# A change to a kernel

A Trainium2 kernel in raw Bass. Each change is traced through the code before it is run; then its result is given, and at the end why.

## The inputs

From the reference program:

~~~python
kernel_name = 'mk_gnn_ffn_d1_gnn_r8_ab3d14'
~~~

The reference program's inputs, by name, type and shape:

~~~text
x: float32 [12500, 256]
src: int32 [212500]
dst: int32 [212500]
L0_gnn_W: float32 [256, 256]
L0_gnn_att_src: float32 [4, 64]
L0_gnn_att_dst: float32 [4, 64]
L0_gnn_bias: float32 [256]
L0_gnn_ln_gamma: float32 [256]
L0_gnn_ln_beta: float32 [256]
L0_ffn_Wr: float32 [256, 8]
L0_ffn_br: float32 [8]
L0_ffn_W1: float32 [8, 256, 512]
L0_ffn_b1: float32 [8, 512]
L0_ffn_W2: float32 [8, 512, 256]
L0_ffn_b2: float32 [8, 256]
L0_ffn_gamma: float32 [256]
L0_ffn_beta: float32 [256]
~~~

## The kernel

This version passes the check below. Parts that the changes do not touch are left out, as marked.

~~~python
from contextlib import ExitStack
import math
import concourse.bass as bass
from concourse import mybir
F32 = mybir.dt.float32
BF16 = mybir.dt.bfloat16
I16 = mybir.dt.int16
I32 = mybir.dt.int32
U32 = mybir.dt.uint32
ALU = mybir.AluOpType
ACT = mybir.ActivationFunctionType
X = mybir.AxisListType.X
P = 128
TILES = 14
EARLY = 10
ACT_TILES = 4
CHUNK = TILES * P
GATHERS = TILES - 1
# ... lines 19 to 24 stand in the diff
PAIR_RING = 4
TOP16 = (1 << 15) - 1
NEG_SLOPE, LN_EPS, DEN_EPS = 0.2, 1e-5, 1e-16
ROOT_SEED = 1597463007.0
BIG = 1e30
CAPACITY_FACTOR = 1.25
GROUP = 512
def sure_rounds(chunks):
    return ((chunks | RING - 1) - 3) // RING
def sizes(N, E):
    chunks = -(-E // CHUNK)
    sure = sure_rounds(chunks)
    steps = chunks + N // P + 1
    steps = max(0, -(-(steps - 3 - sure * RING) // (RING * WALK))) * RING * WALK + sure * RING + 3
    blocks = -(-(N + P) // (2 * P)) * 2
    groups = -(-N // GROUP)
    return chunks, steps, blocks, groups
class At:
    def __init__(self, k, mul, off):
        self.k, self.mul, self.off = k, mul, off
    def number(self, lead=0):
        return self.k * self.mul + (self.off + lead)
    def slot(self, lead=0, ring=None):
        return (self.off + lead) % (ring or self.mul)
    def landed(self, dmas, lead=0, ring=None):
        ring = ring or self.mul
        return self.k * (16 * dmas * (self.mul // ring)) + 16 * dmas * ((self.off + lead) // ring + 1)
class Ticks:
    def __init__(self, sem, names, back):
        self.sem, self.names, self.back, self.at = sem, names.split(), back, 0
        assert len(set(self.names)) == len(self.names)
    def mark(self, name, ins):
        assert self.names[self.at % len(self.names)] == name, (name, self.names[self.at % len(self.names)])
        self.at += 1
        ins.then_inc(self.sem, 1)
    def value(self, name, at, lead=0):
        n = len(self.names)
        return at.k * (n * at.mul) + ((at.off + lead + self.back) * n + self.names.index(name) + 1)
    def wait(self, eng, name, at, lead=0):
        eng.wait_ge(self.sem, self.value(name, at, lead))
    def skip(self, eng, names, at):
        i = self.names.index(names[0])
        assert self.names[i:i + len(names)] == list(names) and self.at % len(self.names) == i
        eng.wait_ge(self.sem, self.value(names[0], at) - 1)
        eng.sem_inc(self.sem, len(names))
        self.at += len(names)
    def credit(self, eng, ahead=(), rounds=0):
        full = self.back - (rounds or bool(ahead))
        self.at = self.names.index(ahead[0]) if ahead else 0
        eng.sem_inc(self.sem, len(self.names) * full + self.at)
    def rest(self, eng, ahead, then=None):
        n, a = self.names.index(then[0]) if then else len(self.names), self.at
        assert self.names[a - len(ahead):a] == list(ahead)
        if a < n:
            eng.wait_ge(self.sem, len(self.names) * (self.back - 1) + a)
            eng.sem_inc(self.sem, n - a)
        self.at = n if then else 0
def build(nc, x, src_t, dst, W, att_src, att_dst, g_bias, g_gamma, g_beta, Wr, br, W1, b1, W2, b2,
          f_gamma, f_beta, out, N, E):
    D = x.shape[1]
    H, C = att_src.shape
    NE, _, F = W1.shape
    KD, KF = D // P, F // P
    chunks, STEPS, BLOCKS, GROUPS = sizes(N, E)
    SURE = sure_rounds(chunks)
    HC1 = H * (C + 1)
    ONE, AS, AD = HC1, HC1 + 1, HC1 + 1 + H
    TW = AD + H
    R5 = 1 + H
    SR = R5 * TILES
    SHIFT, HAS = HC1, HC1 + H
    AW = HAS + 1
    SCHED = 256
    assert N + 2 * P <= TOP16
    assert STEPS + 8 <= SCHED and SR <= P and D == H * C
    QB = GROUP // P
    PAIRS = BLOCKS // 2
# ... lines 102 to 107 stand in the diff
    with ExitStack() as ctx:
        def sb(name, shape, dt=F32):
            return ctx.enter_context(nc.sbuf_tensor(name, shape, dt))
        def sem(name):
            return ctx.enter_context(nc.semaphore(name))
        bank = [ctx.enter_context(nc.psum_tensor(f"bank{i}", [P, 512], F32)) for i in range(8)]
        table = nc.dram_tensor("table", [BLOCKS * P, TW], F32, kind="Internal").ap()
        dst16 = nc.dram_tensor("dst16", [chunks * CHUNK], I16, kind="Internal").ap()
        x_src = nc.dram_tensor("x_src", [chunks * P, D], F32, kind="Internal").ap()
        x_mid = nc.dram_tensor("x_mid", [XO_ROWS, D], F32, kind="Internal").ap()
# ... lines 118 to 122 left out
        zeros = sb("zeros", [P, D])
        g_aff = sb("g_aff", [P, 3, D])
        f_aff = sb("f_aff", [P, 2, D])
# ... lines 126 to 138 left out
        step_tab = sb("step_tab", [1, 2, SCHED], I32)
        w_tab = sb("w_tab", [P, SCHED])
        tot_i = sb("tot_i", [1, 2], I32)
        turn = sb("turn", [1, 5])
        idx = [sb(f"idx{i}", [P, TILES], I32) for i in range(RING)]
        dst_s = sb("dst_s", [SR, 2, P], I16)
        dst_b = sb("dst_b", [P, 2, CHUNK], I16)
        tab_w = sb("tab_w", [P, RING, TW])
        x_w = sb("x_w", [P, RING, D])
# ... lines 148 to 152 left out
        rows = sb("rows", [P, RING, TILES, TW])
# ... lines 154 to 159 left out
        sel = sb("sel", [P, RING])
        mask = sb("mask", [P, RING])
        newseg = sb("newseg", [SR, 2, P + 1])
# ... lines 163 to 173 left out
        adsh = sb("adsh", [P, RING, 2 * H])
# ... lines 175 to 180 left out
        acc = sb("acc", [P, AW])
        carry = sb("carry", [1, AW])
# ... lines 183 to 190 left out
        mpen = sb("mpen", [P, RING])
# ... lines 192 to 197 left out
        x_o = sb("x_o", [P, 2, D + 2])
# ... lines 199 to 215 left out
        flat_rows = rows[:, :, :, :].rearrange("p a t c -> p (a t c)")
        flat_oh = oh[:, :, :, :].rearrange("p a t n -> p (a t n)")
        def part(flat, at, *shape):
            names = "abcd"[:len(shape)]
            assert at + math.prod(shape) <= flat.shape[1]
# ... lines 221 to 224 left out
        row_out = part(flat_msg, n_in, PAIR_RING, 2, TW)
# ... lines 226 to 229 left out
        assert 2 * TILES * HC1 - 2 * QB * D >= max(TILES * HC1, 2 * KF * GROUP)
        slot_size, n_w = TILES * TW, 2 * KD * F
        EP = chunks * TILES
        wide = flat_rows[:, 0:EP].bitcast(I32)
        x_idx = flat_oh[:, 0:chunks * TILES].bitcast(I32)
# ... lines 235 to 240 stand in the diff
        w2_sb = part(flat_rows, slot_size + n_w, 2, KF, D)
        fo = part(flat_rows, slot_size + 2 * n_w, 2, QB, D)
        fxT = part(flat_rows, 3 * slot_size, 2, KD, GROUP)
        assert 3 * QB * D <= slot_size and slot_size + 2 * n_w + 2 * QB * D <= 3 * slot_size
        s_w = sem("s_w")
# ... lines 246 to 249 left out
        s_pad = sem("s_pad")
        s_sched = sem("s_sched")
        s_wide = sem("s_wide")
        s_narrow = sem("s_narrow")
        s_dst16 = sem("s_dst16")
        s_idx = [sem(f"s_idx{i}") for i in range(RING)]
        s_dst = [sem(f"s_dst{i}") for i in range(2)]
        s_rows = [sem(f"s_rows{i}") for i in range(RING)]
        s_win = [sem(f"s_win{i}") for i in range(RING)]
# ... lines 259 to 265 stand in the diff
        s_fw1 = [[sem(f"s_fw1_{i}_{half}") for half in range(2)] for i in range(2)]
        s_fb1 = sem("s_fb1")
        s_fw2 = sem("s_fw2")
        s_fx = [sem(f"s_fx{i}") for i in range(3)]
        s_stored = sem("s_stored")
        s_const = sem("s_const")
        s_pool = sem("s_pool")
# ... lines 273 to 275 left out
        s_nested = sem("s_nested")
        s_granted = sem("s_granted")
        s_dve_held = sem("s_dve_held")
        s_sp_held = sem("s_sp_held")
        s_turn = sem("s_turn")
# ... lines 281 to 284 left out
        dve2 = Ticks(sem("dve2"), """
            EDGE_V self_z ZE self_l LE SEL* D MASK* DMIN self_d LAST_HI* LAST_R* LAST_MID* MPEN* LAST_LO* st_m msg0 mv_m msg1 msg2 msg3 r_t msg4
            wcur^ r_sc newseg^ r_mn node^ r_d1 r_d pen^ NODE_V* RUNMAX^ NOHAS* LASTMAX^ MTILE* ohT0^ MNODE* AD* MAXSELF* ohT^ ZN*
# ... lines 288 to 290 left out
        act2 = Ticks(sem("act2"), """oh_b* we we_act carry msgs0 asrc^ msgs rexp acc carried oh* xrow xT wself selfm ln2 y2 lhs ln1 y1 xln xrstd""", 6)
        pe2 = Ticks(sem("pe2"), "nodemax* agg lT^ xrow xT lastT^ turned^ expand* carry half router", 6)
        fin = At(0, 1, 0)
# ... lines 294 to 329 left out
        pads = [(r, min(P, XO_ROWS - r)) for r in range(N, XO_ROWS, P)]
        block = ctx.enter_context(nc.Block())
        def row(v):
            return v.rearrange("(a d) -> a d", a=1)
        def head_cols(ap):
            return ap.rearrange("p (h c) -> p h c", h=H)
        def over(ap, n):
            return ap.unsqueeze(len(ap.shape)).to_broadcast([*ap.shape, n])
        def hold(eng, counted):
            eng.sem_inc(counted, 1)
        def four(k, step):
            for j in range(RING):
                step(At(k, RING, j + 1), -2, 5)
        def far_rounds(eng, total, step, long=False):
            with eng.If(total > SURE * RING + 3):
                with eng.Fori(SURE, (STEPS - 3) // RING, WALK) as far:
                    with eng.If(far * RING + 3 < total):
                        with nc.Fori(far, far + WALK, engines=[eng.engine], hint_back_edge=long) as k:
                            with eng.If(k * RING + 3 < total):
                                four(k, step)
                        hold(eng, s_nested)
        def walk(eng, total, step, long=False):
            for j in range(-4, 1):
                step(At(0, RING, j), -j, 5)
            with nc.Fori(0, SURE, engines=[eng.engine], hint_back_edge=long) as k:
                four(k, step)
            hold(eng, s_nested)
            far_rounds(eng, total, step, long)
        def among(lo, hi):
            return [lo <= lag <= hi for lag in (-2, -1, 0, 1, 2, 3, 4, 5)]
        def behind(total):
            return [At(total // RING, RING, j) for j in (1, 2, 3)]
# ... lines 362 to 377 stand in the diff
            eng.wait_ge(s_setup, N_SETUP)
            return eng.value_load(tot_i[0:1, 0:1], min_val=SURE * RING + 3, max_val=STEPS)
        @block.sync
        def _(sp):
            sp.dma_start(wx[:, :, 0:D], W.rearrange("(k p) n -> p k n", p=P)).then_inc(s_w, 16)
            def load_pair(at, lead):
                sp.dma_start(x_in[:, at.slot(lead), :, :],
                             x[bass.ds(at.number(lead) * PAIR, PAIR), :].rearrange("(p b) d -> p b d", b=2))\
                  .then_inc(s_x[at.slot(lead)], 16)
            for b in range(3):
                load_pair(At(0, PAIR_RING, 0), b)
            sp.wait_ge(s_setup, 1)
            sp.dma_start(first[:, 0:chunks],
                         dst[0:chunks * CHUNK].rearrange("(a c e) -> a c e", a=1, e=CHUNK)[:, :, 0],
                         allow_slow_non_contiguous=True).then_inc(s_sched, 16)
            for i, v in enumerate((g_bias, g_gamma, g_beta)):
# ... lines 394 to 401 stand in the diff
                sp.dma_start(table[bass.ds(at.number(lead) * PAIR, PAIR), :].rearrange("(p b) c -> p b c", b=2),
                             row_out[:, at.slot(lead), :, :]).then_inc(s_tab[at.slot(lead)], 16)
            def store_x(i):
                landed = sum(p.stop - p.start for p in x_parts[i % x_ring:i + 1:x_ring])
                sp.wait_ge(s_xrow[i % x_ring], 16 * landed)
                hold(sp, s_sp_held)
                sp.dma_start(*x_rows_out(x_parts[i])).then_inc(s_xsrc[i % x_ring], 16)
            def pair(at, more, stores=True):
                if more:
                    p1_pe.wait(sp, "T*", at, -2)
                    hold(sp, s_sp_held)
                    p1_dve.wait(sp, "stats*", at, -2)
                    hold(sp, s_sp_held)
                    load_pair(at, 3)
# ... lines 416 to 422 stand in the diff
                    pair(at, True)
            def load_edges(at):
                slot = at.slot(1)
                c = sp.value_load(step_tab[0:1, 1, bass.ds(at.number(5), 1)], min_val=0, max_val=chunks - 1)
                sp.dma_start(idx[slot][:, :], src_t[bass.ds(c * P, P), :]).then_inc(s_idx[slot], 16)
            def load_dst(slot, c):
                sp.dma_start(dst_s[:, slot, :], dst16.rearrange("(t o e) -> t o e", o=1, e=P)
                             [bass.ds(c * TILES, TILES), :, :].to_broadcast([TILES, R5, P])).then_inc(s_dst[slot], 16)
                sp.dma_start(dst_b[:, slot, :], dst16.rearrange("(a e) -> a e", e=CHUNK)
                             [bass.ds(c, 1), :].to_broadcast([P, CHUNK])).then_inc(s_dst[slot], 16)
            def load_window(at, lead):
                slot = at.slot(lead)
                w = sp.value_load(step_tab[0:1, 0, bass.ds(at.number(lead), 1)], min_val=0, max_val=N)
                sp.dma_start(tab_w[:, slot, :], table[bass.ds(w, P), :]).then_inc(s_win[slot], 16)
                sp.dma_start(x_w[:, slot, :], x[bass.ds(w, P), :]).then_inc(s_win[slot], 16)
            def load_x(slot, c):
                sp.dma_start(xe[:, slot, :], x_src[bass.ds(c * P, P), :]).then_inc(s_xe[slot], 16)
            def step(at, lo, hi):
                before, prev, own, ahead, far, to_row, to_turn, to_load = among(lo, hi)
                if to_load:
                    dve2.wait(sp, "xstat", at, -1)
                    hold(sp, s_sp_held)
                    pe2.wait(sp, "xT", at, -1)
                    hold(sp, s_sp_held)
                    load_x(at.slot(5, 2), sp.value_load(step_tab[0:1, 1, bass.ds(at.number(5), 1)],
                                                        min_val=0, max_val=chunks - 1))
                if ahead:
                    sp.wait_ge(s_rows[at.slot(1)], rows_landed(at, 1))
                    hold(sp, s_sp_held)
                    load_edges(at)
                if far:
                    dve2.wait(sp, "ohT^", at)
                    hold(sp, s_sp_held)
                    load_dst(at.slot(0, 2), sp.value_load(step_tab[0:1, 1, bass.ds(at.number(4), 1)],
                                                          min_val=0, max_val=chunks - 1))
                if prev:
                    sp.wait_ge(s_mid, at.k * (16 * RING) + 16 * (at.off + 1))
                    hold(sp, s_sp_held)
                if prev:
                    dve2.wait(sp, "xmid", at)
                    hold(sp, s_sp_held)
                    w = sp.value_load(step_tab[0:1, 0, bass.ds(at.number(-1), 1)], min_val=0, max_val=N)
                    sp.dma_start(x_mid[bass.ds(w, P), :], x_o[:, at.slot(-1, 2), 0:D]).then_inc(s_mid, 16)
                    if ahead:
                        load_window(at, 3)
            sp.sem_inc(s_mid, 32)
            for at in each_pair(0, PAIR_RING):
                pair(at, True, at.off > 0)
            pairs(PAIR_RING, 2 * PAIR_RING)
            sp.dma_start(wide, dst[0:P * EP].rearrange("(p e) -> p e", p=P)).then_inc(s_wide, 16)
            pairs(2 * PAIR_RING, SCHED_AT[1])
# ... lines 474 to 505 stand in the diff
                sp.dma_start(fx[:, at.slot(lead), :, :],
                             x_mid[bass.ds(at.number(lead) * GROUP, GROUP), :].rearrange("(q p) d -> p q d", p=P))\
                  .then_inc(s_fx[at.slot(lead)], 16)
            dve2.wait(sp, MSGS[-1], last, -2)
            hold(sp, s_sp_held)
            act2.wait(sp, "msgs", last, -2)
            hold(sp, s_sp_held)
            load_group(At(0, 3, 0), 0)
            load_group(At(0, 3, 0), 1)
            step(last, -2, 0)
            step(over_last, -2, -1)
            for slot in range(RING):
                for sem_, n in ((s_idx, (total + (RING - 1 + RING - 1 - slot)) // RING * 16),
                                (s_win, (total + (1 + RING - 1 - slot)) // RING * 32)):
                    sp.wait_ge(sem_[slot], n)
                    hold(sp, s_sp_held)
            for slot in range(2):
                sp.wait_ge(s_dst[slot], (total + (1 + 2 - slot)) // 2 * 32)
                hold(sp, s_sp_held)
                sp.wait_ge(s_xe[slot], (total + (RING - slot)) // 2 * 16)
                hold(sp, s_sp_held)
            sp.wait_ge(s_setup, N_PICKED)
            picked = [sp.value_load(top_ii[0:1, i:i + 1], min_val=0, max_val=NE - 1) for i in range(2)]
            for i, e in enumerate(picked):
# ... lines 530 to 535 left out
            for i, e in enumerate(picked):
                sp.dma_start(w2_sb[:, i, :, :],
                             W2[bass.ds(e, 1), :, :].rearrange("o (k p) f -> p (o k) f", p=P)).then_inc(s_fw2, 16)
                sp.dma_start(b2_sb[:, i, :], b2[bass.ds(e, 1), :].to_broadcast([P, D])).then_inc(s_fw2, 16)
            sp.wait_ge(s_mid, (total + 2) * 16)
            hold(sp, s_sp_held)
            sp3.credit(sp)
            with sp.Fori(0, (GROUPS - 1) // 6) as k:
                for j in range(6):
                    at3, at2 = At(k * 2, 3, j), At(k * 3, 2, j)
                    dve3.wait(sp, "out", at2, -1)
                    hold(sp, s_sp_held)
                    load_group(at3, 2)
                    dve3.wait(sp, "out", at2)
                    hold(sp, s_sp_held)
                    sp.dma_start(out[bass.ds(at2.number() * GROUP, GROUP), :].rearrange("(q p) d -> p q d", p=P),
                                 fo[:, at2.slot(), :, :]).then_inc(s_stored, 16)
                    sp.wait_ge(s_stored, at2.k * 32 + 16 * (j + 1))
                    hold(sp, s_sp_held)
                    sp3.skip(sp, ["stored"], at2)
            last = At(0, 2, GROUPS - 1)
            dve3.wait(sp, "out", last)
            hold(sp, s_sp_held)
            tail = [(r, min(P, N - r)) for r in range((GROUPS - 1) * GROUP, N, P)]
            for q, (r, n) in enumerate(tail):
# ... lines 561 to 564 left out
        @block.gpsimd
        def _(pool):
            pool.iota(iota_col[:, :], [[0, 1]], base=0, channel_multiplier=1,
                      allow_small_or_imprecise_dtypes=True).then_inc(s_const, 1)
            pool.memset(ones[:, :], 1.0).then_inc(s_const, 1)
            pool.memset(eps[:, :], LN_EPS).then_inc(s_const, 1)
            pool.memset(zeros[:, :], 0.0).then_inc(s_const, 1)
            pool.memset(ident[:, :], 0.0).then_inc(s_const, 1)
# ... lines 573 to 602 stand in the diff
                pool.wait_ge(s_tab[j], 16 * (len(range(j, PAIRS, PAIR_RING)) + 1))
            pool.wait_ge(s_dst16, 16)
            def gather(at, lo, hi, repeated=False, cell=0):
# ... lines 606 to 613 stand in the diff
                if not first_row:
                    act2.wait(pool, "msgs", at, -3)
                    hold(pool, s_granted)
                    dve2.wait(pool, MSGS[-1], at, -3)
                    hold(pool, s_granted)
                if repeated and cell == 0:
                    pool.wait_ge(s_turn, at.k * (2 * RING) + 2 * (at.off - SURE * RING))
                    hold(pool, s_granted)
                if not first_row:
                    pe2.wait(pool, "expand*", at, -3)
                if repeated:
                    pool.tensor_tensor(turn[:, cell:cell + 1], turn[:, 2:3], turn[:, 2:3], ALU.add).then_inc(s_turn, 1)
                for t in range(GATHERS):
                    if t == FIRST_ROW:
                        if not first_row:
                            pe2.wait(pool, "lT^", at, -2)
                        if repeated:
                            pool.tensor_tensor(turn[:, cell + 1:cell + 2], turn[:, 2:3], turn[:, 2:3], ALU.add).then_inc(s_turn, 1)
                    pool.indirect_dma_start(rows[:, slot, t, :], None, table,
                                            bass.IndirectOffsetOnAxis(ap=idx[slot][:, t:t + 1], axis=0),
                                            bounds_check=None, oob_is_err=False).then_inc(s_rows[slot], 16)
            for n in range(-4, SURE * RING + 1):
                gather(At(0, RING, n), -n if n < 1 else -2, 5)
            pool.sem_inc(s_turn, 2)
            far_rounds(pool, total, lambda at, lo, hi: gather(at, lo, hi, repeated=True))
            gather(behind(total)[0], -2, 1, repeated=True, cell=3)
        @block.tensor
        def _(pe):
            pe.wait_ge(s_const, 6)
            pe.wait_ge(s_w, 16)
            for k in range(KD):
                pe.matmul(psW[:, 0:D], ones[:, :], wx[:, k, 0:D], start=(k == 0), stop=(k == KD - 1))
            p1_pe.credit(pe, ahead=["T*"])
            def transpose_pair(at, lead):
                pe.wait_ge(s_x[at.slot(lead)], at.landed(1, lead))
                p1_dve.wait(pe, "xT*", at, lead - 3)
                for b in range(2):
                    for k in range(KD):
                        mm = pe.transpose(psX[(at.off + lead) % 2][:, b, k, :],
                                          x_in[:, at.slot(lead), b, k * P:(k + 1) * P], ident[:, :])
                p1_pe.mark("T*", mm)
            transpose_pair(At(0, PAIR_RING, 0), 0)
# ... lines 656 to 661 left out
            def pair(at, more):
# ... lines 663 to 667 left out
                for b in range(2):
                    p1_act.wait(pe, ("lg0", "lg1")[b], at, -2)
                    for k in range(KD):
                        mm = pe.matmul(psH[at.off % 2 * 2 + b], xT[:, at.off % 2, b, k, :], wx[:, k, :],
                                       start=(k == 0), stop=(k == KD - 1))
                    p1_pe.mark(("R0", "R1")[b], mm)
            def pairs(begin, end):
                with pe.Fori(begin // PAIR_RING, end // PAIR_RING) as k:
                    for j in range(PAIR_RING):
                        pair(At(k, PAIR_RING, j), True)
            pairs(0, SCHED_AT[0])
# ... lines 679 to 681 left out
            pairs(SCHED_AT[0], SCHED_AT[1])
# ... lines 683 to 688 left out
            pairs(SCHED_AT[1], PAIRS // PAIR_RING * PAIR_RING)
            for at in each_pair(PAIRS // PAIR_RING * PAIR_RING, PAIRS):
                pair(at, at.number() < PAIRS - 1)
            p1_act.wait(pe, "lg1", each_pair(PAIRS - 1, PAIRS)[0])
            pe.matmul(bank[7][0:1, 0:D], zeros[:, 0:1], zeros[:, :], start=True, stop=False, skip_group_check=True)
            pe.matmul(bank[7][0:1, D:D + 1], zeros[:, 0:1], zeros[:, 0:1], start=False, stop=False,
                      skip_group_check=True)
            pe.matmul(psC[:, 0:D], zeros[:, 0:1], zeros[:, :], start=True, stop=True)
            pe.matmul(psC[:, D:], zeros[:, 0:1], zeros[:, 0:AW - D], start=True, stop=True)
            pe2.credit(pe, rounds=4)
            total = steps_to_run(pe)
            def step(at, lo, hi):
                s, q = at.slot(0, 2), at.slot(-1, 2)
                before, prev, own, ahead, far, to_row, to_turn, to_load = among(lo, hi)
# ... lines 703 to 740 left out
                if to_turn:
                    pe.wait_ge(s_xe[at.slot(4, 2)], at.landed(1, 4, 2))
                    dve2.wait(pe, MSGS[-1], at)
                    act2.wait(pe, "carry", at)
# ... lines 745 to 769 left out
                if prev:
                    dve2.wait(pe, "merged3", at)
                    act2.wait(pe, "carry", at)
                    act2.wait(pe, "xT", at)
                    pe2.mark("carry", pe.matmul(psC, sel[:, at.slot(-1):at.slot(-1) + 1], acc[:, :], start=True, stop=True))
                else:
                    pe2.skip(pe, ["carry"], at)
                if own:
                    act2.wait(pe, "acc", at)
# ... lines 779 to 781 left out
                if prev:
                    act2.wait(pe, "lhs", at)
                    dve2.wait(pe, "mv_m", at)
                    pe2.mark("router", pe.matmul(psZ, m_lhs[:, s:s + 1], x_o[:, s, 0:D + 1], start=False, stop=False,
# ... lines 786 to 788 left out
            walk(pe, total, step)
            ahead_of_last, last, over_last = behind(total)
            step(ahead_of_last, -2, 1)
            step(last, -2, 0)
            step(over_last, -2, -1)
# ... lines 794 to 850 left out
            pe.matmul(psZ, m_lhs[:, 0:1], x_o[:, 0, 0:D + 1], start=False, stop=False, skip_group_check=True)
# ... lines 852 to 857 left out
            pe.wait_ge(s_fwr, 64)
# ... lines 859 to 861 left out
            transpose_rows(At(0, 2, 0), 0)
            pe3.rest(pe, ["xT"])
            pe.wait_ge(s_setup, N_TOP)
            pe.matmul(bank[5][:, 0:2], ones[0:1, :], rt[0:1, WTOP, 0:2], start=True, stop=True).then_inc(s_once, 1)
            pe.wait_ge(s_setup, N_TOP + 1)
            with pe.Fori(0, (GROUPS - 1) // 2) as k:
                for j in range(2):
                    group(At(k, 2, j))
# ... lines 870 to 878 stand in the diff
            for j in range(PAIR_RING):
                act.sem_inc(s_tab[j], 16)
            act.wait_ge(s_pool, 7)
            def pair_rstd(at, lead):
                s = at.slot(lead)
                p1_dve.wait(act, "mv*", at, lead - 1)
                p1_act.mark("ln*", act.activation(y1[:, s, :, 0], mv1[:, s, :, 1], ACT.Ln, bias=eps[:, 0:1]))
                p1_act.wait(act, "ln*", at, lead - 1)
                p1_act.mark("rstd*", act.activation(y1[:, s, :, 1], y1[:, s, :, 0], ACT.Exp, scale=-0.5))
            def pair(at, more):
# ... lines 889 to 891 left out
                for b in range(2):
                    ps, y = psH[at.off % 2 * 2 + b], y1[:, s, b, 1:2]
                    p1_pe.wait(act, ("R0", "R1")[b], at)
                    p1_act.mark(("row0", "row1")[b],
                                act.activation(head_cols(row_out[:, s, b, 0:HC1])[:, :, 0:C], head_cols(ps[:, 0:D]),
                                               ACT.Copy, scale=y))
                    p1_act.mark(("lg0", "lg1")[b],
                                act.activation(row_out[:, s, b, AS:TW], ps[:, D:D + 2 * H], ACT.Copy, scale=y))
                if more:
                    pair_rstd(at, 1)
            pair_rstd(At(0, PAIR_RING, 0), 0)
            p1_act.rest(act, ["ln*", "rstd*"])
            with act.Fori(0, PAIRS // PAIR_RING) as k:
                for j in range(PAIR_RING):
# ... lines 906 to 915 stand in the diff
                before, prev, own, ahead, far, to_row, to_turn, to_load = among(lo, hi)
                def copy_one_hots(to):
                    half = TILES // 2
                    for i in range(2):
                        ins = act.activation(to[:, i * half:(i + 1) * half, :],
                                             psO[i].rearrange("p (t n) -> p t n", n=P), ACT.Copy)
                    return ins
                def messages(tiles, name):
                    for t in tiles:
                        for h in range(H):
                            ins = act.activation(head_cols(msg[:, s, t, :])[:, h, :],
                                                 head_cols(rows[:, at.slot(), t, 0:HC1])[:, h, :], ACT.Copy,
# ... lines 928 to 942 left out
                if before:
                    pe2.wait(act, "carry", at, -1)
                    act2.mark("carry", act.activation(carry[:, :], psC, ACT.Copy))
                else:
                    act2.skip(act, ["carry"], at)
# ... lines 948 to 952 left out
                if far:
# ... lines 954 to 956 left out
                    act2.mark("asrc^", act.activation(asrc[:, :].rearrange("p (t r) -> p t r", r=R5),
                                                      rows[:, at.slot(2), :, ONE:AD], ACT.Copy))
# ... lines 959 to 964 left out
                if prev:
# ... lines 966 to 969 left out
                    pe2.wait(act, "carry", at, -1)
                    act2.mark("acc", act.activation(acc[:, 0:HC1], psA, ACT.Copy))
                    act2.wait(act, "rexp", at)
                    act2.wait(act, "carry", at)
                    for h in range(H):
                        ins = act.activation(head_cols(r_c[:, :])[:, h, :], head_cols(carry[:, 0:HC1])[:, h, :],
                                             ACT.Copy, scale=r_f[:, h:h + 1])
                    act2.mark("carried", ins)
                else:
                    act2.skip(act, ["rexp", "acc", "carried"], at)
# ... lines 980 to 984 left out
                if to_row:
                    row13 = rows[:, at.slot(3), GATHERS, :]
# ... lines 987 to 1011 left out
                if prev:
                    dve2.wait(act, "mv_m", at)
                    act2.mark("ln2", act.activation(ln2[:, 2:3], x_o[:, s, D + 1:D + 2], ACT.Ln, bias=eps[:, 0:1]))
# ... lines 1015 to 1018 left out
                    act2.mark("lhs", act.activation(m_lhs[:, s:s + 1], mask[:, at.slot(-2):at.slot(-2) + 1], ACT.Copy,
# ... lines 1020 to 1033 left out
            walk(act, total, step)
            ahead_of_last, last, over_last = behind(total)
            step(ahead_of_last, -2, 1)
            step(last, -2, 0)
            step(over_last, -2, -1)
            fin_dve.wait(act, "mv_m", fin)
            fin_act.mark("ln2", act.activation(ln2[:, 2:3], x_o[:, 0, D + 1:D + 2], ACT.Ln, bias=eps[:, 0:1]))
# ... lines 1041 to 1044 left out
            fin_act.mark("lhs", act.activation(m_lhs[:, 0:1], mask[:, 2:3], ACT.Copy, scale=ln2[:, 3:4]))
# ... lines 1046 to 1058 left out
            with act.Fori(0, (GROUPS - 1) // 2) as k:
                for j in range(2):
                    group(At(k, 2, j), GROUP)
            group(At(0, 2, GROUPS - 1), QL * P)
        @block.vector
        def _(dve):
# ... lines 1065 to 1069 left out
            def prepare(at, lead):
# ... lines 1071 to 1073 left out
                p1_dve.mark("xT*", dve.tensor_copy(xT[:, (at.off + lead) % 2, :, :, :], psX[(at.off + lead) % 2]))
# ... lines 1075 to 1080 left out
                hold(dve, s_dve_held)
                for b in range(2):
                    ins = dve.bn_aggr(mv1[:, s, b, :], st1[:, s, b, :])
                p1_dve.mark("mv*", ins)
            def prepare_next(p):
# ... lines 1086 to 1091 stand in the diff
                                   att[:, :, :].unsqueeze(1).to_broadcast([P, KD, 2, D]), ALU.mult))
            link(dve.tensor_reduce(wx[:, :, D:], w_att[:, :, :, :].rearrange("p k i (h c) -> p k (i h) c", h=H), X, ALU.add))
            assert done[0] == N_ATT
            prepare(At(0, PAIR_RING, 0), 0)
            p1_dve.rest(dve, ["xT*", "stats*", "mv*"])
            dve.wait_ge(s_once, 1)
            link(dve.scalar_tensor_tensor(out=wx[:, :, :], in0=psW.unsqueeze(1).to_broadcast([P, KD, D + 2 * H]),
                                          scalar=-1.0 / D, in1=wx[:, :, :], op0=ALU.mult, op1=ALU.add))
            assert done[0] == N_WX
# ... lines 1101 to 1112 left out
            link(dve.tensor_tensor_scan(lows[:, 1, 1:256], lows[:, 0, 0:255], zeros[0:1, 0:255], 0.0, ALU.add, ALU.add))
            prepare_next(6)
            link(dve.scalar_tensor_tensor(out=lows[:, 2, :], in0=lows[:, 1, :], scalar=-float(P), in1=first[:, 0:256],
                                          op0=ALU.mult, op1=ALU.add))
            prepare_next(7)
            link(dve.tensor_scalar(tot_i[:, 0:1], lows[:, 1, chunks:chunks + 1], 0.0, None, ALU.add))
            prepare_next(8)
            link(dve.tensor_scalar(tot_i[:, 0:1], tot_i[:, 0:1], RING - 1, None, ALU.bitwise_or))
            assert done[0] == N_LOWS
            for p in range(9, SCHED_AT[0] + 1):
# ... lines 1123 to 1125 left out
            for half in range(2):
                col, p = s_col[:, half, :], SCHED_AT[0] + 1 + half * 9
                link(dve.tensor_scalar(col[:, 0:1], iota_col[:, :], float(half * P), None, ALU.add))
                prepare_next(p)
                link(dve.tensor_scalar(s_cmp[:, 0:chunks], s_both[:, 0, 0:chunks], col[:, 0:1], None, ALU.is_le))
                prepare_next(p + 1)
                link(dve.tensor_reduce(col[:, 1:2], s_cmp[:, 0:chunks], X, ALU.add))
# ... lines 1133 to 1135 left out
                link(dve.tensor_scalar(s_cmp[:, 0:chunks + 1], s_both[:, 0, 0:chunks + 1], col[:, 0:1], 1e9,
                                       ALU.is_gt, ALU.mult))
                prepare_next(p + 4)
                link(dve.tensor_tensor(s_cmp[:, 0:chunks + 1], s_cmp[:, 0:chunks + 1],
                                       s_both[:, 1, 0:chunks + 1], ALU.add))
                prepare_next(p + 5)
                link(dve.tensor_reduce(col[:, 2:3], s_cmp[:, 0:chunks + 1], X, ALU.min))
                prepare_next(p + 6)
                link(dve.scalar_tensor_tensor(out=col[:, 3:4], in0=col[:, 0:1], scalar=float(P), in1=col[:, 2:3],
                                              op0=ALU.mult, op1=ALU.add))
                prepare_next(p + 7)
                link(dve.tensor_scalar(s_out[:, 0, half:half + 1], col[:, 3:4], float(N), None, ALU.min))
                prepare_next(p + 8)
            for i in range(2):
                for half in range(2):
# ... lines 1151 to 1156 stand in the diff
            link(dve.tensor_copy(step_tab[:, :, :], psS[0:1, :].rearrange("p (a s) -> p a s", a=2)))
            prepare_next(SCHED_AT[1] + 2)
            link(dve.tensor_copy(w_tab[:, :], psS[:, 0:SCHED]))
            prepare_next(SCHED_AT[1] + 3)
            assert done[0] == N_SETUP
            with dve.Fori(SCHED_AT[1] // PAIR_RING + 1, PAIRS // PAIR_RING) as k:
                for j in range(PAIR_RING):
                    prepare(At(k, PAIR_RING, j), 1)
            for p in range(PAIRS // PAIR_RING * PAIR_RING, PAIRS - 1):
                prepare_next(p)
            dve.wait_ge(s_aff, 48)
            total = steps_to_run(dve)
            link(dve.tensor_copy(ident_b[:, :], ident[:, :]))
            dve2.credit(dve, rounds=4)
            def step(at, lo, hi, beside=None):
                s, q = at.slot(0, 2), at.slot(-1, 2)
                s4, q4, n4 = at.slot(), at.slot(-1), at.slot(1)
                before, prev, own, ahead, far, to_row, to_turn, to_load = among(lo, hi)
# ... lines 1175 to 1194 left out
                def message(name):
                    t = 2 * MSGS.index(name)
                    mark(own, name, lambda: dve.tensor_tensor(
                        msg[:, s, t:t + 2, :].rearrange("p t (h c) -> p t h c", h=H),
                        rows[:, s4, t:t + 2, 0:HC1].rearrange("p t (h c) -> p t h c", h=H),
# ... lines 1200 to 1204 left out
                def row_variance():
                    done("xstat")
                    hold(dve, s_dve_held)
                    act2.wait(dve, "xln", at, -1)
                    hold(dve, s_dve_held)
                    mark(to_turn, "xvar", lambda: dve.bn_aggr(xmv[:, :], xst[:, :]))
                if lo > 2:
# ... lines 1212 to 1227 left out
                mark(own, "ZE", lambda: dve.tensor_tensor(ze[:, :, :], rows[:, s4, :, AS:AD], edge_v[:, :, 0:H], ALU.add))
# ... lines 1229 to 1234 left out
                pe2.wait(dve, "carry", at, -2)
# ... lines 1236 to 1239 left out
                mark(own, "D", lambda: dve.tensor_tensor(le[:, :, :], ze[:, :, :], edge_v[:, :, H:], ALU.subtract))
                act2.wait(dve, "lhs", at, -1)
                mark(ahead, "MASK*", lambda: dve.tensor_tensor(
                    mask[:, n4:n4 + 1], node[:, q:q + 1], wcur[:, q, 1:2], ALU.is_lt))
# ... lines 1244 to 1255 left out
                mark(ahead, "MPEN*", lambda: dve.tensor_scalar(mpen[:, n4:n4 + 1], mask[:, n4:n4 + 1], BIG, -BIG, ALU.mult, ALU.add))
                done("LAST_MID*")
                mark(ahead, "LAST_LO*", lambda: dve.tensor_tensor(part[2], last_r[:, :, :], part[1], ALU.subtract))
                mark(before, "st_m", lambda: dve.bn_stats(st2[:, :], x_o[:, s, 0:D]))
# ... lines 1260 to 1264 left out
                hold(dve, s_dve_held)
                mark(before, "mv_m", lambda: dve.bn_aggr(x_o[:, s, D:D + 2], st2[:, :]))
                for name in MSGS[1:4]:
                    message(name)
                if prev:
                    act2.wait(dve, "carry", at)
                mark(prev, "r_t", lambda: dve.tensor_scalar(r_t[:, :], carry[:, HAS:HAS + 1], BIG, -BIG, ALU.mult, ALU.add))
                message(MSGS[4])
                mark(far, "wcur^", lambda: dve.tensor_copy(wcur[:, s, :], w_tab[:, bass.ds(at.number(2), 2)]))
# ... lines 1274 to 1321 left out
                if prev:
                    act2.wait(dve, "acc", at)
# ... lines 1324 to 1370 left out
                if prev:
                    dve.wait_ge(s_mid, at.k * (16 * RING) + 16 * at.off)
# ... lines 1373 to 1527 left out
def kernel(**inputs):
# ... lines 1529 to 1531 left out
    N, E = inputs["x"].shape[0], inputs["src"].shape[0]
    chunks, _, blocks, _ = sizes(N, E)
    padded = chunks * CHUNK
    host = {k: _np.ascontiguousarray(v) for k, v in inputs.items()}
    rows = _np.zeros(((blocks + ROWS_RING - 1) * P, host["x"].shape[1]), host["x"].dtype)
# ... lines 1537 to 1544 left out
    arrays.update((k, host[k]) for k in _WEIGHTS)
# ... lines 1546 to 1556 left out
~~~

## The check

Each version is built for the chip and then run in the instruction-level simulator with its race detector on. The run must end, and the outputs must be finite and agree with the reference within bounds. A version can fail by a data race, a semaphore race, a deadlock, NaN or inf, wrong values, a read of memory that it has not written, or a refusal by the build. The simulator fills memory that was never written with NaN and refuses most reads of bytes that still belong to an earlier tile.

## Change 1, to the kernel above

~~~diff
--- before.py
+++ after.py
@@ -19,6 +19,8 @@
 X_BATCH = 3
 X_LAG = 5
 X_SLOT = GATHERS // X_BATCH * X_BATCH
+X_FIRST = 9
+X_AHEAD = 8
 WALK = 5
 RING = 4
 ROWS_RING = 4
@@ -102,6 +104,8 @@
     PAIR = 2 * P
     LOADED = PAIRS // PAIR_RING * PAIR_RING + 3
     SCHED_AT = (3 * PAIR_RING, 9 * PAIR_RING, 11 * PAIR_RING)
+    IDX_AT = range(SCHED_AT[2], SCHED_AT[2] + RING + 1)
+    assert IDX_AT[-1] <= PAIRS // PAIR_RING * PAIR_RING
     assert PAIRS >= 12 * PAIR_RING and LOADED * 2 <= BLOCKS + ROWS_RING - 1
     QL = -(-(N - (GROUPS - 1) * GROUP) // P)
     XO_ROWS = (GROUPS + 1) * GROUP
@@ -235,6 +239,8 @@
         assert 2 * EP <= GATHERS * TW
         x_parts = [slice(i, min(i + X_BATCH, chunks)) for i in range(0, chunks, X_BATCH)]
         x_ring = X_SLOT * (RING - 1) // X_BATCH
+        slot_parts = X_SLOT // X_BATCH
+        x_turn = -len(x_parts) % x_ring
         narrow = flat_rows[:, EP:2 * EP].bitcast(I16)[:, 0:EP]
         fx = part(flat_rows, 0, 3, QB, D)
         w1_sb = part(flat_rows, slot_size, 2, KD, F)
@@ -259,7 +265,7 @@
         s_xidx = sem("s_xidx")
         s_xrow = [sem(f"s_xrow{i}") for i in range(x_ring)]
         s_xsrc = [sem(f"s_xsrc{i}") for i in range(x_ring)]
-        s_xdone = sem("s_xdone")
+        s_xrest = sem("s_xrest")
         s_xe = [sem(f"s_xe{i}") for i in range(2)]
         s_mid = sem("s_mid")
         s_fwr = sem("s_fwr")
@@ -362,16 +368,23 @@
         def each_pair(begin, end):
             return [At(p // PAIR_RING, PAIR_RING, p % PAIR_RING) for p in range(begin, end)]
         def pair_ahead(c):
-            return (c - 2) * PAIRS // chunks
+            return (c - X_AHEAD) * PAIRS // chunks
         def stage(c):
-            c %= x_ring * X_BATCH
+            c = (c + x_turn * X_BATCH) % (x_ring * X_BATCH)
             return (c // X_SLOT + 1) * slot_size + c % X_SLOT * D
+        def parts_of(slot):
+            return [len(x_parts) - x_ring + (slot - 1) * slot_parts + j for j in range(slot_parts)]
         def x_rows_out(part):
             return (x_src.rearrange("(q i) d -> q (i d)", i=chunks)[:, part.start * D:part.stop * D],
                     flat_rows[:, bass.ds(stage(part.start), (part.stop - part.start) * D)])
-        def stored_x(eng):
-            eng.wait_ge(s_xdone, 1)
-            hold(eng, s_nested)
+        def x_taken(eng):
+            for i in range(len(x_parts) - x_ring, len(x_parts)):
+                eng.wait_ge(s_xrow[i % x_ring], 16 * sum(p.stop - p.start for p in x_parts[i % x_ring::x_ring]))
+                hold(eng, s_nested)
+        def x_left(eng, parts):
+            for i in parts:
+                eng.wait_ge(s_xsrc[i % x_ring], 16 * (i // x_ring + 1))
+                hold(eng, s_nested)
         def rows_landed(at, lead):
             return at.landed(GATHERS, lead)
         def steps_to_run(eng):
@@ -394,8 +407,6 @@
                 sp.dma_start(g_aff[:, i, :], row(v).to_broadcast([P, D])).then_inc(s_aff, 16)
             sp.dma_start(wr_sb[:, :, :], Wr.rearrange("(k p) e -> p k e", p=P)).then_inc(s_fwr, 16)
             sp.dma_start(rt[:, 0, :], row(br)).then_inc(s_fwr, 16)
-            for i, v in enumerate((f_gamma, f_beta)):
-                sp.dma_start(f_aff[:, i, :], row(v).to_broadcast([P, D])).then_inc(s_fwr, 16)
             def store_pair(at, lead):
                 p1_act.wait(sp, "lg1", at, lead)
                 hold(sp, s_sp_held)
@@ -416,7 +427,7 @@
                 if stores:
                     store_pair(at, -1)
                 for i, p in enumerate(x_parts):
-                    if pair_ahead(p.stop - 1) + X_LAG == at.number():
+                    if max(pair_ahead(p.stop - 1), 0) + X_LAG == at.number():
                         store_x(i)
             def pairs(begin, end):
                 for at in each_pair(begin, end):
@@ -474,32 +485,41 @@
             sp.wait_ge(s_narrow, 1)
             hold(sp, s_sp_held)
             sp.dma_start(dst16[0:P * EP].rearrange("(p e) -> p e", p=P), narrow).then_inc(s_dst16, 16)
-            pairs(SCHED_AT[1], PAIRS // PAIR_RING * PAIR_RING)
+            pairs(SCHED_AT[1], IDX_AT[0])
             total = steps_to_run(sp)
             for j in range(RING):
+                pairs(IDX_AT[j], IDX_AT[j + 1])
                 c = sp.value_load(step_tab[0:1, 1, j:j + 1], min_val=0, max_val=chunks - 1)
                 sp.dma_start(idx[j][:, :], src_t[bass.ds(c * P, P), :]).then_inc(s_idx[j], 16)
+            pairs(IDX_AT[RING], PAIRS // PAIR_RING * PAIR_RING)
             for at in each_pair(PAIRS // PAIR_RING * PAIR_RING, PAIRS):
                 pair(at, False)
             store_pair(each_pair(PAIRS - 1, PAIRS)[0], 0)
+            for i, p in enumerate(x_parts):
+                if pair_ahead(p.stop - 1) + X_LAG >= PAIRS:
+                    store_x(i)
             sp.wait_ge(s_dst16, 16)
             hold(sp, s_sp_held)
             for j in range(2):
                 load_dst(j, sp.value_load(step_tab[0:1, 1, j:j + 1], min_val=0, max_val=chunks - 1))
+            x_left(sp, range(len(x_parts) - x_ring, len(x_parts)))
+            load_x(0, sp.value_load(step_tab[0:1, 1, 0:1], min_val=0, max_val=chunks - 1))
             for j in range(PAIR_RING):
                 sp.wait_ge(s_tab[j], 16 * (len(range(j, PAIRS, PAIR_RING)) + 1))
                 sp.wait_ge(s_x[j], 16 * len(range(j, LOADED, PAIR_RING)))
-            sp.wait_ge(s_pad, 16 * len(pads))
-            for j in range(RING):
-                load_window(At(0, RING, 0), j)
-            for i, p in enumerate(x_parts):
-                if pair_ahead(p.stop - 1) + X_LAG >= PAIRS:
-                    store_x(i)
-            for j in range(x_ring):
-                sp.wait_ge(s_xsrc[j], 16 * len(x_parts[j::x_ring]))
-            sp.sem_inc(s_xdone, 1)
-            load_x(0, sp.value_load(step_tab[0:1, 1, 0:1], min_val=0, max_val=chunks - 1))
-            walk(sp, total, step)
+            def loop_step(at, lo, hi):
+                step(at, lo, hi)
+                if lo >= 1:
+                    load_window(At(0, RING, 0), RING - lo)
+                if lo == 1:
+                    for i, v in enumerate((f_gamma, f_beta)):
+                        sp.dma_start(f_aff[:, i, :], row(v).to_broadcast([P, D])).then_inc(s_fwr, 16)
+                    for r, n in pads:
+                        sp.dma_start(x_mid[r:r + n, :], zeros[0:n, :]).then_inc(s_pad, 16)
+                if lo == 0:
+                    sp.wait_ge(s_pad, 16 * len(pads))
+                    hold(sp, s_sp_held)
+            walk(sp, total, loop_step)
             ahead_of_last, last, over_last = behind(total)
             step(ahead_of_last, -2, 0)
             def load_group(at, lead):
@@ -573,30 +593,22 @@
             pool.wait_ge(s_const, 5)
             pool.affine_select(out=ident[:, :], in_=ident[:, :], compare_op=ALU.not_equal, fill=1.0, base=0,
                                pattern=[[-1, P]], channel_multiplier=1).then_inc(s_const, 1)
-            pool.memset(row_out[:, :, :, :], 1.0).then_inc(s_pool, 1)
-            pool.memset(newseg[:, :, :], 1.0).then_inc(s_pool, 1)
-            pool.memset(acc[:, :], 1.0).then_inc(s_pool, 1)
-            pool.memset(carry[:, :], 0.0).then_inc(s_pool, 1)
-            pool.memset(mask[:, :], 0.0).then_inc(s_pool, 1)
-            pool.memset(x_o[:, :, :], 0.0).then_inc(s_pool, 1)
             pool.memset(turn[:, :], 0.0)
-            pool.memset(rows[:, :, GATHERS, :], 1.0).then_inc(s_pool, 1)
             def gather_x(c):
                 i, r = divmod(c, X_BATCH)
                 if r == 0 and i >= x_ring:
                     pool.wait_ge(s_xsrc[i % x_ring], 16 * (i // x_ring))
                     hold(pool, s_granted)
-                if c > 1:
+                if c >= X_AHEAD:
                     p1_pe.wait(pool, "T*", each_pair(pair_ahead(c), PAIRS)[0])
                 pool.indirect_dma_start(flat_rows[:, bass.ds(stage(c), D)], None, x,
                                         bass.IndirectOffsetOnAxis(ap=x_idx[:, c * TILES + GATHERS:(c + 1) * TILES], axis=0),
                                         bounds_check=None, oob_is_err=False).then_inc(s_xrow[i % x_ring], 16)
             pool.wait_ge(s_xidx, 16)
-            for c in range(chunks // 3):
+            for c in range(X_FIRST):
                 gather_x(c)
-            pool.wait_ge(s_wide, 16)
-            pool.tensor_scalar(narrow, wide, float(TOP16), None, ALU.min).then_inc(s_narrow, 1)
-            for c in range(chunks // 3, chunks):
+            pool.wait_ge(s_xrest, 16)
+            for c in range(X_FIRST, chunks):
                 gather_x(c)
             total = steps_to_run(pool)
             for j in range(PAIR_RING):
@@ -606,8 +618,8 @@
                 slot = at.slot(1)
                 if not among(lo, hi)[3]:
                     return
-                if at.off + 1 == 1:
-                    stored_x(pool)
+                if 1 <= at.off + 1 < RING:
+                    x_left(pool, parts_of(at.off + 1))
                 pool.wait_ge(s_idx[slot], at.landed(1, 1))
                 hold(pool, s_granted)
                 first_row = lo == 1
@@ -870,9 +882,11 @@
             last_group(At(0, 2, GROUPS - 1))
         @block.scalar
         def _(act):
+            x_lists = src_t[0:chunks * P, :].rearrange("(q i) t -> q (i t)", i=chunks)
+            act.dma_start(x_idx[:, 0:X_FIRST * TILES], x_lists[:, 0:X_FIRST * TILES]).then_inc(s_xidx, 16)
             for i, v in enumerate((att_src, att_dst)):
                 act.dma_start(att[:, i, :], v.rearrange("(a h) c -> a (h c)", a=1).to_broadcast([P, D])).then_inc(s_att, 16)
-            act.dma_start(x_idx, src_t[0:chunks * P, :].rearrange("(q i) t -> q (i t)", i=chunks)).then_inc(s_xidx, 16)
+            act.dma_start(x_idx[:, X_FIRST * TILES:], x_lists[:, X_FIRST * TILES:]).then_inc(s_xrest, 16)
             act.preload_act_table_set("natural_log_exp_and_others")
             p1_act.credit(act, ahead=["ln*", "rstd*"])
             act.wait_ge(s_const, 6)
@@ -906,10 +920,8 @@
                     pair(At(k, PAIR_RING, j), True)
             for at in each_pair(PAIRS // PAIR_RING * PAIR_RING, PAIRS):
                 pair(at, at.number() < PAIRS - 1)
-            for r, n in pads:
-                act.dma_start(x_mid[r:r + n, :], zeros[0:n, :]).then_inc(s_pad, 16)
             act2.credit(act, rounds=4)
-            stored_x(act)
+            x_taken(act)
             total = steps_to_run(act)
             def step(at, lo, hi):
                 s, q = at.slot(0, 2), at.slot(-1, 2)
@@ -1086,6 +1098,13 @@
                 prepare(At(p // PAIR_RING, PAIR_RING, p % PAIR_RING), 1)
             p1_dve.credit(dve, ahead=["xT*", "stats*", "mv*"])
             link(dve.memset(first[:, :], N))
+            dve.memset(row_out[:, :, :, :], 1.0).then_inc(s_pool, 1)
+            dve.memset(newseg[:, :, :], 1.0).then_inc(s_pool, 1)
+            dve.memset(acc[:, :], 1.0).then_inc(s_pool, 1)
+            dve.memset(carry[:, :], 0.0).then_inc(s_pool, 1)
+            dve.memset(mask[:, :], 0.0).then_inc(s_pool, 1)
+            dve.memset(x_o[:, :, :], 0.0).then_inc(s_pool, 1)
+            dve.memset(rows[:, :, GATHERS, :], 1.0).then_inc(s_pool, 1)
             dve.wait_ge(s_w, 16)
             dve.wait_ge(s_att, 32)
             link(dve.tensor_tensor(w_att[:, :, :, :], wx[:, :, 0:D].unsqueeze(2).to_broadcast([P, KD, 2, D]),
@@ -1151,6 +1170,8 @@
                     link(dve.tensor_scalar(s_diag[:, i, half, :], ident[:, :], s_out[:, i, half:half + 1], None, ALU.mult))
                     prepare_next(SCHED_AT[0] + 19 + 2 * i + half)
             assert done[0] == N_DIAG
+            dve.wait_ge(s_wide, 16)
+            dve.tensor_scalar(narrow, wide, float(TOP16), None, ALU.min).then_inc(s_narrow, 1)
             for p in range(SCHED_AT[0] + 23, SCHED_AT[1] + 2):
                 prepare_next(p)
             dve.wait_ge(s_once, 3)
~~~

### Trace

1. The diff, hunk by hunk.
 - Constants `X_FIRST = 9`, `X_AHEAD = 8`; `IDX_AT`, five pair numbers 44..48.
 - `slot_parts`, `x_turn`: rotation of the x staging ring in `flat_rows`.
 - `s_xdone` goes, `s_xrest` comes.
 - `pair_ahead`, `stage`, `parts_of`, `x_taken`, `x_left` touch `s_xrow`, `s_xsrc`, `s_nested`.
 - SP: `f_aff` loads move (`s_fwr`); `store_x` timing is clamped; `idx` loads are spread over pairs 44..47; last `store_x` calls and `load_x(0)` move earlier; `load_window`, `f_aff` and pads go into the walk (`s_win`, `s_pad`).
 - Pool: seven memsets and the `narrow` conversion go; `x_idx` waits split; `x_left` per slot.
 - ACT: `x_idx` load split; pads go; `stored_x` becomes `x_taken`.
 - DVE: the seven memsets (`s_pool`) and `narrow` (`s_narrow`) arrive.

2. Staging positions. `X_SLOT = 13 // 3 * 3 = 12`, `x_ring = 12 * 3 // 3 = 12`, `slot_parts = 4`. With L parts, part i sits at position (i + x_turn) % 12, where x_turn = -L % 12. Part L-12 is at 0 and part L-1 at 11. `stage` gives position 0..3 slot 1, 4..7 slot 2, 8..11 slot 3. `parts_of(1)` is L-12..L-9, so it names slot 1's last occupants. A negative i (small L) gives `16 * (i // 12 + 1)` = 0, a wait that passes. Positions and waits agree.

3. Can a gather overwrite a staged part still being stored? `gather_x` waits `s_xsrc[i % x_ring]` at `16 * (i // x_ring)` for i >= 12, which is the store of part i-12. In the edge phase, `1 <= at.off + 1 < RING` selects n = 0, 1, 2, the first gathers into slots 1, 2, 3, each after `x_left`. Slot 0 holds only `wide` and `narrow`; n = -1 comes after `pool.wait_ge(s_dst16, 16)`. In the far loop off+1 is 2..5, so `x_left` repeats for 2 and 3; those counts are already final and only `s_nested` grows. Closed.

4. Pacing. For c = 8, `pair_ahead` is 0, so `T*` of pair 0 is awaited; c < 8 has no wait. Part 0 (c = 2) has a negative value, clamped to 0, and is stored at pair 5; parts 1 and 2 also at pair 5. Parts with value + 5 >= PAIRS are stored after the loop, so each part is stored once. Could SP block for ever? At pair p+5 SP has already loaded pairs through p+7, while the gather needs only `T*` of pair p. The ring wait needs an earlier store in SP's program. No cycle.

5. Split `x_idx`. Columns 0..125 are signalled by `s_xidx` and serve c = 0..8, whose last index column is 8*14+13 = 125. The rest follows `s_xrest`. No gather reads an unloaded column. `x_idx` shares bytes with `oh`: ACT's `x_taken` waits the whole count of every `s_xrow`, so all gathers have landed and no longer need the indices before ACT's one-hot writes. ACT's other early write, `row13`, is tile 13, outside the staging, which uses 12*D <= 13*TW. Closed.

6. `load_x(0)` reads rows of every part in `x_src`. `x_left(sp, range(L-12, L))` waits each of the twelve `s_xsrc` at its total, and each later part on one semaphore was gated by the earlier store. Every row is written.

7. `narrow` on DVE. SP issues `wide` after pair 7; DVE waits `s_wide` after `N_DIAG`, with prepares beyond pair 30 done. SP's wait on `s_narrow` comes after pair 35, whose loads need `stats*` of pair 33; the prepares before the conversion reach that far. int32 to int16 through fp32 is exact, since `N + 2 * P <= TOP16`. All operands are in SBUF. The chain `s_narrow`, DMA, `s_dst16`, Pool remains. Closed.

8. Memsets on DVE. Seven increments meet `act.wait_ge(s_pool, 7)`. They precede `dve.wait_ge(s_w, 16)` and depend on nothing. `rows[:, :, GATHERS, :]` is disjoint from staging, `wide` and `narrow`. `row_out`, `carry` and `acc` are next written by ACT after the wait; DVE's later uses come after ACT's progress. Closed.

9. What did the removed Pool instructions order? `pool.memset(turn[:, :], 0.0)` carries no increment. Before, `rows` memset with `s_pool` and then `narrow` with `s_narrow` followed it on Pool, so their completion implied its own, and `s_dst16` brought that back to Pool. Now no printed Pool compute instruction with an increment stands between it and the first `tensor_tensor` reading `turn[:, 2:3]`. Is that an unordered pair? `turn` is one partition, so a single Q7 core owns both; the Trainium skill's GPSIMD page says Pool is strict FIFO per Q7 and warns only about a different core's partitions. In between lie all `gather_x` gathers and the edge gathers up to `SURE * RING`, plus `pool.sem_inc(s_turn, 2)`. On the chip the read is safe. Whether the detector wants a semaphore here is not shown, though `pool.wait_ge(s_const, 5)` before `affine_select` shows care about such pairs. A residual risk.

10. Windows. The start-up steps are lo = 4, 3, 2, 1, 0 at numbers -4..0. `RING - lo` gives windows 0, 1, 2, 3 at steps -4..-1, so step n loads window n+4. The steady loop loads n+3 after `xmid` of step n, which is later. At n = -2 SP first waits `ohT^`(-2), of which the steady order shows no need for window n+3. Step 0 loads none and step 1 loads 4. Each slot gets 32 once. `s_tab` totals are waited before the walk. No deadlock.

11. Pads and `f_aff`. Pads are issued at lo = 1 and waited at lo = 0, before step 1's first `x_mid` store (`prev`), so overlapping rows are ordered. `zeros` is ordered through ACT's `s_const` wait and `lg1`. `s_fwr` still totals 16+16+32 = 64 for `pe.wait_ge(s_fwr, 64)`. `f_aff` has its own tensor; its use falls in the final phase.

12. `idx` loads. `steps_to_run(sp)` comes after pair 43, whose loads need `stats*` of pair 41. DVE prepares that only after the setup, which completes by `prepare_next(39)`, so `step_tab` is ready. Pairs 44..47 then 48 onward are each visited once; `IDX_AT[-1]` = 48 fits PAIRS >= 48. The per-slot `s_idx` counts are unchanged.

13. Weighing. No certain failure follows. The riskiest new access is the reuse of staging by edge gathers, closed by `x_left(pool, parts_of(at.off + 1))`; the moved windows close by being earlier than the steady order. What remains is the `turn` memset, which lost its trailing signalled instruction; a race report there would be the first failure, but the per-core order covers it. The forecast is a pass.

Verdict before the run: it passes the check (chance of passing: 66 in 100).

### Result

The version failed with a data race.

~~~text
RaceCondition: Single-core race (core 0)
READ(turn) without proper synchronization with prior op WRITE(turn) which is Pool instruction #12, but this READ is only synchronized with Pool instructions through #11.
Prior Instruction I-2591 :  PL Memset out=[dt.float32@turn_set:[[5, 1], [1, 5]]] mode=Const constant=0 
Current Instruction I-9042 :  PL TensorTensor wait:S[pe2]>=R[Pool_tmp_9039] out=[dt.float32@turn_set+3:[[5, 1], [1, 1]]] in=[dt.float32@turn_set+2:[[5, 1], [1, 1]], dt.float32@turn_set+2:[[5, 1], [1, 1]]] op=AluOpType.add  update:S[s_turn]++1
~~~

## Trying a fix

Step 9 of the trace found this gap. The memset of `turn` is Pool instruction #12 and has no increment; the far rounds' `tensor_tensor` (I-9042) reads `turn[:, 2:3]` synchronized only through #11. The removed signalled memsets and `narrow` covered #12. A signalled Pool instruction must follow it: `affine_select` serves without changing counts.

~~~diff
--- before.py
+++ after.py
@@ -591,8 +591,8 @@
             pool.memset(zeros[:, :], 0.0).then_inc(s_const, 1)
             pool.memset(ident[:, :], 0.0).then_inc(s_const, 1)
+            pool.memset(turn[:, :], 0.0)
             pool.wait_ge(s_const, 5)
             pool.affine_select(out=ident[:, :], in_=ident[:, :], compare_op=ALU.not_equal, fill=1.0, base=0,
                                pattern=[[-1, P]], channel_multiplier=1).then_inc(s_const, 1)
-            pool.memset(turn[:, :], 0.0)
             def gather_x(c):
                 i, r = divmod(c, X_BATCH)
~~~

The memset now precedes `affine_select`, whose increment brings `s_const` to 6. PE waits for 6 before its `T*` marks, and `gather_x` waits for `T*` from c = 8 on, so the order returns to Pool before any read of `turn`. No count, wait or allocation changes. The race lay in the far rounds, so much of the change had already run; a later fault or wrong values could still show. A pass is the likelier outcome. Chance of passing: 84 in 100.

The patched version passed the check.

The run confirms that the reordered memset satisfies the check; the patched version was not run on a chip. It cures the ordering and adds no wait. Of the memsets moved, only that of `rows` followed `turn`'s. The output `turn_set+3` belongs to the final `gather` with `cell=3`, not to the far rounds. "must follow it" is too strong: the memset's own increment, with a wait, would serve.

## Why change 1 failed

The rule is the message's: the read must be synchronized with the prior Pool write. Before the change, `pool.tensor_scalar(narrow, wide, ...)` followed the memset, and its completion came back to Pool through `s_narrow`, SP's DMA and `pool.wait_ge(s_dst16, 16)`.

On a chip only the checker objects: both operands start at the same partition, so one Q7 core does both, in FIFO order by the Trainium skill's TensorE page, and no printed line uses the sums, only `s_turn`. Not run.

The trace in hindsight. Step 9 had the exact pair, the lost chain through `narrow` and `s_dst16`, and the missing increment, and left it as "A residual risk". Step 13 then dismissed it: "the per-core order covers it". It assumed that chip order on one core satisfies the race detector.

The printed code argued otherwise. Pool waits with `pool.wait_ge(s_const, 5)` between its own memset of `ident` and the `affine_select` reading `ident`, although both cover the same partitions and so the same cores. The reported add's waits, on `s_xsrc`, `s_idx`, `act2`, `dve2` and `pe2`, lead back to no Pool compute completion after that memset; the `gather_x` semaphores report DMAs.

Step 9 also credits the GPSIMD page with strict FIFO per Q7; those words are on the TensorE page, while the GPSIMD page says that a core starts the next Pool instruction as soon as it finishes its share of the one before, which for a single core comes to the same. Step 13 ranked the staging reuse above this pair and should have put the pair first.

To carry over. When a change moves signalled instructions off the Pool queue, list every earlier Pool write without its own increment and find which completion wait still covers it before the next read of those bytes; same-core order did not satisfy this checker.
